# A change to a kernel

A Trainium2 kernel in raw Bass. Each change is traced through the code before it is run; then its result is given, and at the end why.

## The inputs

From the reference program:

~~~python
kernel_name = 'mk_xattn_ffn_d2_seqx_r8_77e9d5'
~~~

The reference program's inputs, by name, type and shape:

~~~text
x: float32 [4, 256, 256]
itok_BxS_13_99985: int32 [4, 256]
ctx_2048: float32 [4, 256, 256]
L0_ffn_weight: bfloat16 [256, 256]
L1_xattn_Wq: float32 [256, 256]
L1_xattn_bq: float32 [256]
L1_xattn_Wkv: float32 [256, 512]
L1_xattn_bkv: float32 [512]
L1_xattn_Wp: float32 [256, 256]
L1_xattn_bp: float32 [256]
L1_ffn_weight: float32 [256, 256]
L1_ffn_bias: float32 [256]
~~~

## The kernel

This version passes the check below. Parts that the changes do not touch are left out, as marked.

~~~python
from contextlib import ExitStack
import concourse.bass as bass
from concourse import mybir
P = 128
F32 = mybir.dt.float32
BF16 = mybir.dt.bfloat16
I16 = mybir.dt.int16
I32 = mybir.dt.int32
F16 = mybir.dt.float16
U8 = mybir.dt.uint8
ALU = mybir.AluOpType
ACT = mybir.ActivationFunctionType
AX = mybir.AxisListType
EPS = 1e-5
ROUND = 1.5 * 2.0 ** 23
E4M3_MAX = 448.0
E4M3_MIN_NORMAL = 2.0 ** -6
E4M3_ROUND = 1.5 * 2.0 ** 20
LN255 = 5.541263545158426
VOCAB = 12500
FIRST_MAINS = 3
QT_BANK = 5
KEY_PARTS = (4, 6)
NORM_AT = 4
PARTS = 3
PAIRS = 4
PT = 4
UNPACK_LAG = 6
WEIGH_LAG = 7
FILLERS = 4
HALF_UNIT = 2.0 ** 24
DIVIDE_AT = 8
def build(nc, x, tok, ctx_in, w8, wq, bq, wkv, bkv, wp, bp, wt, bt, scratch, out):
    T = x.shape[0] * x.shape[1]
    D = x.shape[2]
    NT = T // P
    NK = ctx_in.shape[0] * ctx_in.shape[1]
    KT = NK // P
    E = ctx_in.shape[0]
    C = D // P
    H = 16
    HD = D // H
    NP = H // 2
    PER = VOCAB // E
    SCALE = 1.0 / HD ** 0.5
    assert (T, D, NK, E) == (1024, 256, 1024, 4)
    x_v = x.rearrange("b s d -> (b s) d").rearrange("(p t) d -> p t d", t=NT)
    out_rows = out.rearrange("b s d -> (b s) d")
# ... lines 49 to 51 left out
    with ExitStack() as st:
        def sb(name, shape, dt=F32):
            return st.enter_context(nc.sbuf_tensor(name, shape, dt))
        def sem(name):
            return st.enter_context(nc.semaphore(name))
# ... lines 57 to 79 left out
        ctx = sb("ctx", [P, KT, D])
        ctxT = sb("ctxT", [P, C, NK])
        wkv_s = sb("wkv_s", [P, C, 2 * D])
        wq_s = sb("wq_s", [P, C, D])
# ... lines 84 to 90 left out
        identf = sb("identf", [P, P])
        identb = sb("identb", [P, P], BF16)
        onesf = sb("onesf", [P, P])
        ln255 = sb("ln255", [P, 1])
# ... lines 95 to 99 left out
        kinv = sb("kinv", [P, KT, H])
        kq = sb("kq", [P, KT, H, HD])
        krest = sb("krest", [P, KT, H, HD])
        ksplit = sb("ksplit", [P, KT * H, 4, HD], BF16)
        keysT = sb("keysT", [P, 2, NP, NK], BF16)
        vmax = sb("vmax", [P, D])
        vmaxT = sb("vmaxT", [P, C])
# ... lines 107 to 142 left out
        G = 2
        NG = NT // G
# ... lines 145 to 154 left out
        qint = ksplit[:, :, :, :].rearrange("p (t h) s d -> p t h (s d)", h=H)
        qT = kv[:, :, :].bitcast(BF16).rearrange("p t (j q) -> p t j q", q=P)
        nmax = sb("nmax", [P, 4])
        ebias = sb("ebias", [P, 4])
        PW = NK + NK // 2
        prob_low = ctx[:, :, :].rearrange("p r d -> p (r d)").bitcast(I16)[:, 0:2 * PW].rearrange("p (w x) -> p w x", x=PW)
        prob_high = ctxT[:, :, :].rearrange("p c n -> p (c n)").bitcast(I16)[:, 0:2 * PW].rearrange("p (w x) -> p w x", x=PW)
        rawT = ksplit[:, :, :, :].rearrange("p a s d -> p (a s d)").bitcast(I16)[:, 0:PAIRS * PW].rearrange(
            "p (w r q) -> p w r q", w=PAIRS, q=P)
        byteT = gates[:, :, :].rearrange("p i d -> p (i d)").bitcast(I16).rearrange("p (w b j q) -> p w b j q", w=PT, j=2, q=P)
        lsum = sb("lsum", [P, NT, H])
        linv = sb("linv", [P, H])
        att = krest[:, :, :, :].rearrange("p t h d -> p t (h d)")
        attT = sb("attT", [P, 2, 2 * C, P])
        x4 = vq
        ps = st.enter_context(nc.psum_tensor("ps", [P, 8, 512], F32))
        TRB = [4, 5]
        KVB = [6, 7, 2, 3]
        NS = 3
        PV_BANKS = [6, 7, 6]
        ld_ctx = [sem("ld_ctx0"), sem("ld_ctx1")]
        ld_x, ld_tok, ld_wkv, ld_bkv = sem("ld_x"), sem("ld_tok"), sem("ld_wkv"), sem("ld_bkv")
        ld_w8, ld_wt, ld_wq, ld_wp, ld_b = sem("ld_w8"), sem("ld_wt"), sem("ld_wq"), sem("ld_wp"), sem("ld_b")
        scattered, ld_sorted, ld_order = sem("scattered"), sem("ld_sorted"), sem("ld_order")
        stored = sem("stored")
        consts, idents = sem("consts"), sem("idents")
        dve_done, act_done, pool_done = sem("dve_done"), sem("act_done"), sem("pool_done")
        mask_ready, colsum_full, colsum_ready = sem("mask_ready"), sem("colsum_full"), sem("colsum_ready")
        ranks_full, dest_ready, rowid_ready = sem("ranks_full"), sem("dest_ready"), sem("rowid_ready")
        sched_ready, extra_ready = sem("sched_ready"), sem("extra_ready")
        ctxT_full, ctxT_by_dve, ctxT_by_act = sem("ctxT_full"), sem("ctxT_by_dve"), sem("ctxT_by_act")
        kv_full, kv_ready = sem("kv_full"), sem("kv_ready")
        wide_full, wide_used = sem("wide_full"), sem("wide_used")
        w_ready = sem("w_ready")
        sums1_ready, rstd_ready, h_ready = sem("sums1_ready"), sem("rstd_ready"), sem("h_ready")
        sums2_ready, rstd2, h2_ready = sem("sums2_ready"), sem("rstd2"), sem("h2_ready")
        sums3_ready, rstd3, h3_ready = sem("sums3_ready"), sem("rstd3"), sem("h3_ready")
        sums4_ready, rstd4, h4_ready = sem("sums4_ready"), sem("rstd4"), sem("h4_ready")
# ... lines 193 to 206 left out
        qT_full, qT_by_act = sem("qT_full"), sem("qT_by_act")
        q_turned = [sem(f"q_turned{t}") for t in range(NT)]
        s_full, max_ready, scaled_max, bias_ready = sem("s_full"), sem("max_ready"), sem("scaled_max"), sem("bias_ready")
        exp_done, unpacked, pv_done = sem("exp_done"), sem("unpacked"), sem("pv_done")
        turned = [sem(f"turned{i}") for i in range(PAIRS)]
        linv_ready, att_ready, x3b_ready = sem("linv_ready"), sem("att_ready"), sem("x3b_ready")
        attT_full, attT_ready, proj_full = sem("attT_full"), sem("attT_ready"), sem("proj_full")
        h4T_full, h4T_ready, tern_full, x4_ready = sem("h4T_full"), sem("h4T_ready"), sem("tern_full"), sem("x4_ready")
        def pair_turned(eng, t, w):
            eng.wait_ge(turned[w % PAIRS], t * (16 * (NP // PAIRS)) + 16 * (w // PAIRS + 1))
        def prob_of(w):
            return (prob_low if w % PAIRS < 2 else prob_high)[:, w % 2, :]
        def before(t, u, d=1):
            return (t, u - d) if u >= d else (t - 1, u - d + H)
        def count(t, u):
            return t * H + (u + 1)
        def first_tile(t):
            return t == 0
        def score_buffer(k, u):
            return (k * H + u) % NS
        def score_banks(k, u):
            first = 2 * score_buffer(k, u)
            return ps[:, first:first + 2, :].rearrange("p a n -> p (a n)")
        def tiles(engine, body):
            for t in range(NT):
                body(t, t % NS)
        job_list = [("main", t) for t in range(FIRST_MAINS)] + [("extra", e) for e in range(1, E)]
        job_list += [("main", t) for t in range(FIRST_MAINS, NT)]
        JOBS = len(job_list)
        def sums_step(t):
            return FIRST_MAINS + E + 1 + t // 2 if t <= FIRST_MAINS else t + E + 1
        def tiles_at(step):
            return [t for t in range(NT) if sums_step(t) == step]
        TURN_BANKS = [4, 5, 2, 3]
        PRODUCT_BANKS = [0, 1, 6, 7]
        block = st.enter_context(nc.Block())
        @block.sync
        def _(sp):
            for g in range(2):
                sp.dma_start(ctx[:, 4 * g:4 * g + 4, :], ctx_v[:, 4 * g:4 * g + 4, :]).then_inc(ld_ctx[g], 16)
            sp.dma_start(wkv_s[:, :, :], wkv.rearrange("(c p) n -> p c n", p=P)).then_inc(ld_wkv, 16)
            sp.dma_start(w8_s[:, :, :], w8.rearrange("(c p) n -> p c n", p=P)).then_inc(ld_w8, 16)
            sp.dma_start(wt_s[:, :, :], wt.rearrange("(c p) n -> p c n", p=P)).then_inc(ld_wt, 16)
            sp.dma_start(wq_s[:, :, :], wq.rearrange("(c p) n -> p c n", p=P)).then_inc(ld_wq, 16)
# ... lines 251 to 255 left out
            sp.dma_start(token_of[:, :].unsqueeze(2), sorted_v[:, :, D:D + 1].bitcast(I32),
                         allow_slow_non_contiguous=True).then_inc(ld_order, 16)
            sp.wait_ge(consts, 6)
            sp.wait_ge(klo, 1)
            for r in range(KT):
                for a in range(2):
                    sp.dma_start_transpose(keysT[:, a, :, r * P:(r + 1) * P],
                                           ksplit[:, r * H:(r + 1) * H, :, :].rearrange("p a s d -> p (a s d)")).then_inc(
                                               keys_turned[r], 16)
            def attention(t, k):
                for w in range(NP):
                    sp.wait_ge(exp_done, count(t, 2 * w + 1))
                    if not (first_tile(t) and w < PAIRS):
                        sp.wait_ge(pv_done, count(*before(t, 2 * w + 1, 2 * PAIRS)))
                    else:
                        for i in range(max(1, w * PW // NK), (w * PW + PW - 1) // NK + 1):
                            sp.wait_ge(q_turned[i], 16)
                    sp.dma_start_transpose(rawT[:, w % PAIRS, :, :], prob_of(w)).then_inc(turned[w % PAIRS], 16)
            sp.wait_ge(vals_ready, 1)
            for t in range(1, NT):
                sp.wait_ge(qint_ready, (1, 3)[t // (NT // 2)])
                sp.wait_ge(qcopy_ready, (2, 3)[t // (NT // 2)])
                sp.dma_start_transpose(qT[:, t, :, :], qint[:, t, :, :].rearrange("p h x -> p (h x)")).then_inc(q_turned[t], 16)
            sp.wait_ge(qT_full, 1)
            tiles(sp, attention)
        @block.gpsimd
        def _(pool):
            n = [0]
            def step(ins):
                n[0] += 1
                ins.then_inc(pool_done, 1)
                pool.wait_ge(pool_done, n[0])
            g = nc.gpsimd
            g.memset(identf[:, :], 0.0).then_inc(consts, 1)
            g.memset(identb[:, :], 0.0).then_inc(consts, 1)
            g.memset(onesf[:, :], 1.0).then_inc(consts, 1)
            g.memset(half[:, :], -0.5).then_inc(consts, 1)
            g.memset(ln255[:, :], LN255).then_inc(consts, 1)
            pool.wait_ge(consts, 5)
            for m in (identf, identb):
                g.affine_select(out=m[:, :], in_=m[:, :], compare_op=ALU.not_equal, fill=1.0, base=0,
                                pattern=[[-1, P]], channel_multiplier=1).then_inc(idents, 1)
# ... lines 298 to 309 left out
            def inverse_root(lo, hi, signal=None):
                step(g.tensor_scalar(vareps[:, lo:hi], mv[:, lo:hi, 1], EPS, None, ALU.add))
                root = g.tensor_tensor(rstd[:, lo:hi], vareps[:, lo:hi], half[:, 0:hi - lo], ALU.pow)
                if signal is None:
                    step(root)
                else:
                    root.then_inc(signal, 1)
            pool.wait_ge(sums1_ready, 1)
# ... lines 318 to 327 left out
            g.tensor_tensor(krest[:, :, :, :], kq[:, :, :, :],
                            kscale[:, :, :].unsqueeze(3).broadcast_to([P, KT, H, HD]), ALU.mult).then_inc(kd_ready, 1)
            pool.wait_ge(khi, 2)
            g.tensor_tensor(k3, k3, ksplit[:, :, 0, :], ALU.subtract).then_inc(krest1, 1)
# ... lines 332 to 342 left out
            for r in range(KT):
                pool.wait_ge(keys_turned[r], 32)
                for a in range(2):
                    if r + a:
                        pool.wait_ge(keys_zeroed, 2 * r + a)
                    other = slice(P // 2, P) if a == 0 else slice(0, P // 2)
                    g.memset(keysT[other, a, :, r * P:(r + 1) * P].bitcast(F32), 0.0).then_inc(keys_zeroed, 1)
            pool.wait_ge(keys_zeroed, 2 * KT)
            for k in range(2):
                pool.wait_ge(sums3_ready, k + 1)
                inverse_root(k * NT // 2, (k + 1) * NT // 2, rstd3)
            def exp_bias(t, u):
                pool.wait_ge(max_ready, count(t, u))
                if not (first_tile(t) and u < 4):
                    pool.wait_ge(exp_done, count(*before(t, u, 4)))
                slot = slice(u % 4, u % 4 + 1)
                g.tensor_scalar(ebias[:, slot], nmax[:, slot], qscale[:, t, u:u + 1], LN255,
                                ALU.mult, ALU.add).then_inc(bias_ready, 1)
            def unpack(t, u):
                pair_turned(pool, t, u // 2)
                if not (first_tile(t) and u < 2 * PT):
                    pool.wait_ge(pv_done, count(*before(t, u, 2 * PT)))
                g.tensor_copy(byteT[:, (u // 2) % PT, :, :, :],
                              rawT[:, (u // 2) % PAIRS, 0:KT // 2, :].bitcast(U8).rearrange(
                                  "p b (q j) -> p b j q", j=2)).then_inc(unpacked, 1)
            def attention(t, k):
                for u in range(H):
                    exp_bias(t, u)
                    if u % 2 == 0 and not (first_tile(t) and u < UNPACK_LAG):
                        unpack(*before(t, u, UNPACK_LAG))
            pool.wait_ge(ld_b, 48)
            for k in range(2):
                part = slice(k * NT // 2, (k + 1) * NT // 2)
                pool.wait_ge(h3_ready, (k + 1) * NT // 2)
                g.tensor_tensor(xs[:, part, :], xs[:, part, :], bp_b[:, :].unsqueeze(1).broadcast_to([P, NT // 2, D]),
                                ALU.add).then_inc(x3b_ready, 1)
            pool.wait_ge(x3b_ready, 2)
            pool.wait_ge(qinv_ready, 2)
            tiles(pool, attention)
            def fourth_root(g2):
                pool.wait_ge(sums4_ready, g2 + 1)
                inverse_root(G * g2, G * g2 + G, rstd4)
            def scatter_output(g2):
                pool.wait_ge(x4_ready, g2 + 1)
                for t in range(G * g2, G * g2 + G):
                    g.indirect_dma_start(out_rows, bass.IndirectOffsetOnAxis(ap=token_of[:, t:t + 1], axis=0),
                                         x4[:, t, :], None).then_inc(stored, 16)
# ... lines 390 to 401 left out
        def _(act):
# ... lines 403 to 411 left out
            def copy_hT(j):
                act.wait_ge(hT_full, j + 1)
                if j >= 2:
                    act.wait_ge(z_full, j - 1)
                a.copy(hT[:, j % 2, 0:C, :], ps[:, TRB[0], 0:D].rearrange("p (c q) -> p c q", c=C)).then_inc(hT_ready, 1)
            def copy_guT(j):
                act.wait_ge(guT_full, j + 1)
                if j >= 2:
                    act.wait_ge(y_full, j - 1)
                a.copy(guT[:, j % 2, :, :], ps[:, TRB[1], 0:D].rearrange("p (c q) -> p c q", c=C)).then_inc(guT_ready, 1)
            def second_norm(t):
                act.wait_ge(rstd2, t + 1)
                a.activation(hs[:, t, :], xs[:, t, :], ACT.Identity, bias=nmr[:, t:t + 1],
                             scale=rstd[:, t:t + 1]).then_inc(h2_ready, 1)
            def key_parts(s):
                k3 = krest[:, :, :, :].rearrange("p r h d -> p (r h) d")
                for i, (need, done) in enumerate(((kd_ready, khi), (krest1, kmid))):
                    if s - KEY_PARTS[i] in (0, 1):
                        rows = slice((s - KEY_PARTS[i]) * KT * H // 2, (s - KEY_PARTS[i] + 1) * KT * H // 2)
                        act.wait_ge(need, 1)
                        a.copy(ksplit[:, rows, i, :], k3[:, rows, :]).then_inc(done, 1)
# ... lines 433 to 451 left out
            def copy_h8(g):
                act.wait_ge(h8T_full, g + 1)
                if g >= 2:
                    act.wait_ge(o8_full, g - 1)
                a.copy(h8T[:, g % 2, :, :].rearrange("p c q -> p (c q)"),
                       ps[:, 6 + g % 2, :].bitcast(BF16)[:, 0:G * D]).then_inc(h8T_ready, 1)
            def scale_o8(g):
                act.wait_ge(o8_full, g + 1)
                if g >= 2:
                    act.wait_ge(x2_ready, g - 1)
                a.activation(o8[:, g % 2, :], ps[:, g % 2, :], ACT.Copy, scale=sab[:, 0:1]).then_inc(o8_ready, 1)
            copy_h8(0)
            for g in range(NG):
                if g + 1 < NG:
                    copy_h8(g + 1)
                scale_o8(g)
            def copy_group(g, full, dst, bank, free_after, signal):
                act.wait_ge(full, g + 1)
                if g >= 2:
                    act.wait_ge(free_after, g - 1)
                a.copy(dst[:, g % 2, :, :].rearrange("p c q -> p (c q)"), ps[:, bank, :]).then_inc(signal, 1)
            for g in range(NG):
                copy_group(g, h3T_full, hT, g, q_full, h3T_ready)
            for k in range(2):
                rows = slice(k * NT // 2 * H, (k + 1) * NT // 2 * H)
                act.wait_ge(qint_ready, 1 + k)
                for i in range(1 + k, PARTS):
                    a.copy(ksplit[:, rows, i, :], ksplit[:, rows, 0, :]).then_inc(qcopy_ready, 1)
                if k == 0:
                    act.wait_ge(qT_full, 1)
                    a.copy(qT[:, 0, :, :].rearrange("p j q -> p (j q)"), ps[:, QT_BANK, :].bitcast(BF16)).then_inc(qT_by_act, 1)
            def head_exp(t, k, u):
                w = u // 2
                act.wait_ge(bias_ready, count(t, u))
                if u % 2 == 0 and not (first_tile(t) and w < PAIRS):
                    pair_turned(act, *((t, w - PAIRS) if w >= PAIRS else (t - 1, w - PAIRS + NP)))
                if u % 2 == 0:
                    probs = prob_of(w)[:, 0:NK // 2].bitcast(U8).rearrange("p (b q j) -> p b q j", q=P, j=2)
                    s_in = score_banks(k, u).rearrange("p (b j q) -> p b q j", j=2, q=P)
                else:
                    probs, s_in = prob_of(w)[:, NK // 2:PW], score_banks(k, u)
                a.activation(probs, s_in, ACT.Exp,
                             bias=ebias[:, u % 4:u % 4 + 1], scale=qscale[:, t, u:u + 1],
                             accum_out=lsum[:, t, u:u + 1]).then_inc(exp_done, 1)
            def attention(t, k):
                for u in range(H):
                    head_exp(t, k, u)
            tiles(act, attention)
            def copy_att(g):
                copy_group(g, attT_full, attT, TURN_BANKS[g], proj_full, attT_ready)
            def copy_h4(g):
                copy_group(g, h4T_full, hT, TURN_BANKS[g], tern_full, h4T_ready)
            copy_att(0)
            copy_att(1)
            copy_att(2)
            copy_h4(0)
            copy_h4(1)
            copy_att(3)
            copy_h4(2)
            copy_h4(3)
        @block.vector
        def _(dve):
            v = nc.vector
            n = [0]
            def step(ins):
                n[0] += 1
                ins.then_inc(dve_done, 1)
                dve.wait_ge(dve_done, n[0])
# ... lines 520 to 530 left out
            step(v.tensor_tensor(ranks[:, :, :], ps[:, 5, 0:E * NT].rearrange("p (e t) -> p e t", e=E), mask[:, :, :],
                                 ALU.mult))
            step(v.tensor_reduce(dest_f[:, :], ranks[:, :, :].rearrange("p e t -> p t e"), AX.X, ALU.add))
            v.tensor_copy(dest[:, :], dest_f[:, :]).then_inc(dest_ready, 1)
            step(v.tensor_copy(starts[:, :], ps[:, 5, E * NT:E * NT + E]))
# ... lines 536 to 554 left out
            def wide_wait():
                wide_uses[0] += 1
                dve.wait_ge(wide_full, wide_uses[0])
            def wide_free(ins):
                ins.then_inc(wide_used, 1)
                dve.wait_ge(wide_used, wide_uses[0])
            def fp8_round(t, e, q, signal):
                step(v.tensor_scalar(e.bitcast(I32), t.bitcast(I32), 0x7F800000, None, ALU.bitwise_and))
                step(v.tensor_scalar(e, e, E4M3_MIN_NORMAL, E4M3_ROUND, ALU.max, ALU.mult))
                step(v.tensor_tensor(t, t, e, ALU.add))
                v.tensor_tensor(q, t, e, ALU.subtract).then_inc(signal, 1)
            def weights(r):
                if r == 0:
                    dve.wait_ge(ld_w8, 16)
                    v.tensor_reduce(wamax[:, :], w8_s[:, :, :], AX.XY, ALU.max,
                                    apply_absolute_value=True).then_inc(w_ready, 1)
                if r == 1:
                    wide_wait()
                    wide_free(v.tensor_reduce(w1[:, 0:1], ps[0:1, 5, 0:P], AX.X, ALU.max))
                    v.tensor_scalar(w1[:, 1:2], w1[:, 0:1], 1.0 / E4M3_MAX, 1e-12, ALU.mult, ALU.max).then_inc(w_ready, 1)
                if r == 3:
                    wide_wait()
# ... lines 577 to 584 left out
            def first_norm_sums():
                dve.wait_ge(ld_sorted, 16)
                for t in range(NT):
                    v.bn_stats(stats[:, t, :], xs[:, t, :]).then_inc(dve_done, 1)
                n[0] += NT
                dve.wait_ge(dve_done, n[0])
                for t in range(NT):
                    last = v.bn_aggr(mv[:, t, :], stats[:, t, :])
                last.then_inc(sums1_ready, 1)
# ... lines 594 to 600 left out
            dve.wait_ge(kv_ready, KT)
            kk = kv[:, :, 0:D].rearrange("p r (h d) -> p r h d", d=HD)
            dve.wait_ge(rstd_ready, 1)
            for t in range(NT):
                v.tensor_scalar(hs[:, t, :], xs[:, t, :], mv[:, t, 0:1], rstd[:, t:t + 1],
                                ALU.subtract, ALU.mult).then_inc(h_ready, 1)
            def background(s):
# ... lines 608 to 617 left out
                if s in (3, 4):
                    c = s - 3
                    v.tensor_reduce(vmax[:, c * P:(c + 1) * P], kv[:, :, D + c * P:D + (c + 1) * P].rearrange("p r c -> p c r"),
                                    AX.X, ALU.max, apply_absolute_value=True).then_inc(vmax_ready, 1)
                if s == 6:
                    wide_wait()
# ... lines 624 to 653 left out
            def largest_h(t):
                dve.wait_ge(h2_ready, t + 1)
                v.tensor_reduce(hmax[:, t:t + 1], hs[:, t, :], AX.X, ALU.max,
                                apply_absolute_value=True).then_inc(hmax_ready, 1)
            def gate(j):
                z = ps[:, j % 2, 0:D]
                dve.wait_ge(sig_ready, j + 1)
                step(v.tensor_tensor(zz[:, j % 2, :], z, sig[:, j % 2, :], ALU.mult))
                if j >= 2:
                    dve.wait_ge(guT_full, j - 1)
                v.tensor_tensor(gu[:, j % 2, :], z, zz[:, j % 2, :], ALU.mult).then_inc(gu_ready, 1)
            def add_expert(j):
                y = ps[:, 2 + j % 2, 0:D]
                dve.wait_ge(y_full, j + 1)
                kind, which = job_list[j]
                if kind == "extra":
                    dve.wait_ge(extra_ready, 2 * which)
                    row, rows_mask = xs[:, first_tiles[which - 1], :], extra_mask[:, which - 1:which]
                else:
                    row, rows_mask = xs[:, which, :], is_main[:, which:which + 1]
                v.scalar_tensor_tensor(row, y, rows_mask, row, ALU.mult, ALU.add).then_inc(y_added, 1)
                dve.wait_ge(y_added, j + 1)
            def second_sums(t):
                step(v.bn_stats(stats[:, t, :], xs[:, t, :]))
                v.bn_aggr(mv[:, t, :], stats[:, t, :]).then_inc(sums2_ready, 1)
# ... lines 679 to 692 left out
            dve.wait_ge(hmax_ready, NT)
            v.tensor_reduce(hmax1[:, :], hmax[:, :], AX.X, ALU.max).then_inc(hmax_ready, 1)
            wide_wait()
            wide_free(v.tensor_reduce(h1[:, 0:1], ps[0:1, 7, 0:P], AX.X, ALU.max))
            v.tensor_scalar(h1[:, 1:2], h1[:, 0:1], 1.0 / E4M3_MAX, 1e-12, ALU.mult, ALU.max).then_inc(hmax_ready, 1)
            wide_wait()
            wide_free(v.tensor_copy(hscale[:, :], ps[:, 7, 0:1]))
            v.tensor_tensor(sab[:, :], hscale[:, :], w8scale[:, :], ALU.mult)
            v.reciprocal(hinv[:, :], hscale[:, :]).then_inc(hinv_ready, 1)
            def tokens_of(a, g):
                return a[:, G * g:G * g + G, :].rearrange("p t d -> p (t d)")
            for g0 in range(0, NG, 2):
                pair = (g0, g0 + 1)
# ... lines 706 to 708 left out
                stages = (
                    lambda g: v.tensor_scalar(fe[:, g % 2, :].bitcast(I32), tokens_of(hs, g).bitcast(I32),
                                              0x7F800000, None, ALU.bitwise_and),
                    lambda g: v.tensor_scalar(fe[:, g % 2, :], fe[:, g % 2, :], E4M3_MIN_NORMAL, E4M3_ROUND,
                                              ALU.max, ALU.mult),
                    lambda g: v.tensor_tensor(tokens_of(hs, g), tokens_of(hs, g), fe[:, g % 2, :], ALU.add),
                )
# ... lines 716 to 726 left out
            def norm_tiles(lo, hi, signal):
                for t in range(lo, hi):
                    v.tensor_scalar(hs[:, t, :], xs[:, t, :], mv[:, t, 0:1], rstd[:, t:t + 1],
                                    ALU.subtract, ALU.mult).then_inc(signal, 1)
            def group_sums(g):
                for t in range(G * g, G * g + G):
                    v.bn_stats(stats[:, t, :], xs[:, t, :]).then_inc(dve_done, 1)
                n[0] += G
                dve.wait_ge(dve_done, n[0])
                for t in range(G * g, G * g + G):
                    last = v.bn_aggr(mv[:, t, :], stats[:, t, :])
                return last
            for g in range(NG):
                dve.wait_ge(o8_ready, g + 1)
                v.tensor_tensor(tokens_of(xs, g), tokens_of(xs, g), o8[:, g % 2, :], ALU.add).then_inc(x2_ready, 1)
                dve.wait_ge(x2_ready, g + 1)
                last = group_sums(g)
                if g % 2:
                    last.then_inc(sums3_ready, 1)
                if g == 2:
                    dve.wait_ge(h8T_full, NG)
                    dve.wait_ge(rstd3, 1)
                    norm_tiles(0, NT // 2, h3_ready)
            dve.wait_ge(rstd3, 2)
            norm_tiles(NT // 2, NT, h3_ready)
            dve.wait_ge(vn_ready, 1)
            v.tensor_scalar(vals[:, :, :], vq[:, :, :], ROUND, ROUND, ALU.add, ALU.subtract).then_inc(vals_ready, 1)
            def head_max(t, k, u):
                dve.wait_ge(s_full, count(t, u))
                if not (first_tile(t) and u < 4):
                    dve.wait_ge(bias_ready, count(*before(t, u, 4)))
                v.tensor_reduce(nmax[:, u % 4:u % 4 + 1], score_banks(k, u), AX.X, ALU.max,
                                negate=True).then_inc(max_ready, 1)
            dve.wait_ge(ld_b, 48)
            bq_g = bq_b[:, :].unsqueeze(1).broadcast_to([P, G, D])
            for k in range(2):
                for g in range(k * NG // 2, (k + 1) * NG // 2):
                    dve.wait_ge(q_full, g + 1)
                    v.tensor_tensor(qraw[:, G * g:G * g + G, :, :].rearrange("p t h d -> p t (h d)"),
                                    ps[:, 4 + g, :].rearrange("p (t d) -> p t d", d=D), bq_g,
                                    ALU.add).then_inc(qraw_ready, 1)
                dve.wait_ge(qraw_ready, (k + 1) * NG // 2)
                h2 = NT // 2
                part = slice(k * h2, (k + 1) * h2)
                step(v.tensor_reduce(qmax[:, part, :], qraw[:, part, :, :], AX.X, ALU.max, apply_absolute_value=True))
                step(v.tensor_scalar(qscale[:, part, :], qmax[:, part, :], SCALE / 127.0, 1e-8, ALU.mult, ALU.max))
                step(v.reciprocal(qinv[:, part, :], qscale[:, part, :]))
                v.tensor_scalar(qinv[:, part, :], qinv[:, part, :], SCALE, None, ALU.mult).then_inc(qinv_ready, 1)
                dve.wait_ge(qinv_ready, k + 1)
                step(v.tensor_tensor(qraw[:, part, :, :], qraw[:, part, :, :],
                                     qinv[:, part, :].unsqueeze(3).broadcast_to([P, h2, H, HD]), ALU.mult))
                if k == 0:
                    for r in range(KT):
                        dve.wait_ge(keys_turned[r], 32)
                for i in range(1 + k):
                    v.tensor_scalar(ksplit[:, k * h2 * H:(k + 1) * h2 * H, i, :],
                                    qraw[:, part, :, :].rearrange("p t h d -> p (t h) d"), ROUND, ROUND,
                                    ALU.add, ALU.subtract).then_inc(qint_ready, 1)
            def invert_sums(t):
                dve.wait_ge(exp_done, count(t, H - 1))
                v.reciprocal(linv[:, :], lsum[:, t, :]).then_inc(linv_ready, 1)
            def divide(t, k):
                dve.wait_ge(linv_ready, t + 1)
                dve.wait_ge(pv_done, count(t, H - 1))
                v.tensor_tensor(att[:, t, :].rearrange("p (h d) -> p h d", d=HD),
                                ps[:, PV_BANKS[k % NS], 0:D].rearrange("p (h d) -> p h d", d=HD),
                                linv[:, :].unsqueeze(2).broadcast_to([P, H, HD]), ALU.mult).then_inc(att_ready, 1)
            def attention(t, k):
                for u in range(H):
                    head_max(t, k, u)
                    if u == 1 and not first_tile(t):
                        invert_sums(t - 1)
                    if u == DIVIDE_AT and not first_tile(t):
                        divide(t - 1, k - 1)
            tiles(dve, attention)
            invert_sums(NT - 1)
            def fourth_norm(g):
                dve.wait_ge(rstd4, g + 1)
                norm_tiles(G * g, G * g + G, h4_ready)
                step(v.tensor_tensor(x4[:, G * g:G * g + G, :], xs[:, G * g:G * g + G, :],
                                     bt_b[:, :].unsqueeze(1).broadcast_to([P, G, D]), ALU.add))
            def add_projection(g):
                dve.wait_ge(proj_full, g + 1)
                step(v.tensor_tensor(tokens_of(xs, g), ps[:, PRODUCT_BANKS[g], :], tokens_of(xs, g), ALU.add))
                group_sums(g).then_inc(sums4_ready, 1)
            def add_ternary(g):
                dve.wait_ge(tern_full, g + 1)
                v.tensor_tensor(tokens_of(x4, g), ps[:, PRODUCT_BANKS[g], :], tokens_of(x4, g), ALU.add).then_inc(x4_ready, 1)
# ... lines 815 to 829 left out
        def _(pe):
# ... lines 831 to 834 left out
            pairs = E * NT
            m.matmul(ps[0:pairs, 4, 0:P], masks, onesf[:, :], start=True, stop=True).then_inc(colsum_full, 1)
            m.matmul(ps[:, 5, 0:pairs], tri[:, :], masks, start=True, stop=False)
            pe.wait_ge(colsum_ready, 1)
            m.matmul(ps[:, 5, 0:pairs], colsum[:, :], tri[0:pairs, 0:pairs], start=False, stop=True)
            m.matmul(ps[:, 5, pairs:pairs + E], colsum[:, :], tri[0:pairs, 0:pairs:NT], start=True,
                     stop=True).then_inc(ranks_full, 1)
            for g in range(2):
                pe.wait_ge(ld_ctx[g], 16)
# ... lines 844 to 848 left out
            def weights(r):
# ... lines 850 to 854 left out
                if r == 2:
                    pe.wait_ge(w_ready, 2)
                    pe.wait_ge(wide_used, 1)
                    m.matmul(wide[:, 0:1], onesf[0:1, :], w1[:, 1:2], start=True, stop=True).then_inc(wide_full, 1)
                if r == KT - 1:
                    pe.wait_ge(w_ready, 3)
                    pe.wait_ge(wide_used, 2)
                    for c in range(C):
                        for i in range(C):
                            last = m.transpose(wide.bitcast(BF16)[:, i * D + c * P:i * D + (c + 1) * P],
                                               w8q[:, c, i * P:(i + 1) * P], identb[:, :])
                    last.then_inc(wide_full, 1)
            pe.wait_ge(ctxT_by_dve, 2)
# ... lines 868 to 877 left out
            def expert_hT(j):
                kind, which = job_list[j]
                if kind == "extra":
                    pe.wait_ge(extra_ready, 2 * which - 1)
                    h = extra_h[:, which - 1, :]
                else:
                    pe.wait_ge(h_ready, which + 1)
                    h = hs[:, which, :]
# ... lines 886 to 889 left out
                last.then_inc(hT_full, 1)
            def expert_product(j, bank, lhs, full):
                kind, which = job_list[j]
                e = which if kind == "extra" else tile_experts[which]
                for c in range(C):
                    last = m.matmul(ps[:, bank, 0:D], lhs[:, c, :], ctxT_e[:, c, e, :], start=(c == 0), stop=(c == C - 1))
                last.then_inc(full, 1)
            def background(s):
# ... lines 898 to 902 left out
                if s == 7:
                    pe.wait_ge(vdiag_ready, 1)
                    pe.wait_ge(wide_used, 4)
                    for c in range(C):
                        last = m.matmul(ps[:, 7, c * P:(c + 1) * P], onesf[:, :], vdiag[:, c, :], start=True, stop=True)
                    last.then_inc(wide_full, 1)
                if s == JOBS + 1:
# ... lines 910 to 916 left out
            def expert_gu(j):
                pe.wait_ge(gu_ready, j + 1)
                if j >= 1:
                    pe.wait_ge(guT_ready, j)
                else:
                    pe.wait_ge(wide_used, 3)
                for c in range(C):
                    last = m.transpose(ps[:, TRB[1], c * P:(c + 1) * P], gu[:, j % 2, c * P:(c + 1) * P], identf[:, :])
                last.then_inc(guT_full, 1)
# ... lines 926 to 949 left out
            pe.wait_ge(wide_used, 7)
            m.matmul(ps[:, 7, 0:1], onesf[0:1, :], h1[:, 1:2], start=True, stop=True).then_inc(wide_full, 1)
            pe.wait_ge(wide_used, 8)
            def h8_turn(g):
                pe.wait_ge(h8_ready, g + 1)
                if g >= 2:
                    pe.wait_ge(h8T_ready, g - 1)
                h8t = ps[:, 6 + g % 2, :].bitcast(BF16)
                for c in range(G * C):
                    last = m.transpose(h8t[:, c * P:(c + 1) * P], h8[:, g % 2, c * P:(c + 1) * P], identb[:, :])
                last.then_inc(h8T_full, 1)
            def h8_product(g):
                pe.wait_ge(h8T_ready, g + 1)
                if g >= 2:
                    pe.wait_ge(o8_ready, g - 1)
                for i in range(G):
                    for c in range(C):
                        last = m.matmul(ps[:, g % 2, i * D:(i + 1) * D], h8T[:, g % 2, i * C + c, :], w8T[:, c, :],
                                        start=(c == 0), stop=(c == C - 1))
                last.then_inc(o8_full, 1)
# ... lines 970 to 975 left out
            pe.wait_ge(o8_ready, NG)
            def turn_group(g, src, bank, need, full):
                pe.wait_ge(need, G * g + G)
                for t in range(G * g, G * g + G):
                    for c in range(C):
                        k = (t % G) * C + c
                        last = m.transpose(ps[:, bank, k * P:(k + 1) * P], src[:, t, c * P:(c + 1) * P], identf[:, :])
                last.then_inc(full, 1)
            def product_group(g, lhs, w, bank, need, full):
                pe.wait_ge(need, g + 1)
                for i in range(G):
                    for c in range(C):
                        last = m.matmul(ps[:, bank, i * D:(i + 1) * D], lhs[:, g % 2, i * C + c, :], w[:, c, :],
                                        start=(c == 0), stop=(c == C - 1))
                last.then_inc(full, 1)
            for g in range(NG + 1):
                if g < NG:
                    turn_group(g, hs, g, h3_ready, h3T_full)
                if g >= 1:
                    product_group(g - 1, hT, wq_s, 4 + g - 1, h3T_ready, q_full)
            def scores(t, k, u):
                if not (first_tile(t) and u < NS):
                    pe.wait_ge(exp_done, count(*before(t, u, NS)))
                if u == 0 and not first_tile(t):
                    pe.wait_ge(q_turned[t], 16)
                bank = 2 * score_buffer(k, u)
                for b in range(2):
                    last = m.matmul(ps[:, bank + b, :], qT[:, t, u // 2, :], keysT[:, u % 2, u // 2, 512 * b:512 * b + 512],
                                    start=True, stop=True)
                last.then_inc(s_full, 1)
            pe.wait_ge(qint_ready, 1)
            pe.wait_ge(qcopy_ready, 2)
            for j in range(NP):
                last = m.transpose(ps[:, QT_BANK, :].bitcast(BF16)[:, j * P:(j + 1) * P],
                                   qint[:, 0, 2 * j:2 * j + 2, :].rearrange("p a x -> p (a x)"), identb[:, :])
            last.then_inc(qT_full, 1)
            def weigh(t, k, u, fillers=True):
                if u % 2 == 0:
                    pe.wait_ge(unpacked, t * NP + u // 2 + 1)
                else:
                    pair_turned(pe, t, u // 2)
                if u == 0 and k % NS == 0 and not first_tile(t):
                    pe.wait_ge(att_ready, t)
                if u == 0 and k % NS == 2:
                    pe.wait_ge(att_ready, t - 1)
                if fillers:
                    idle = ps[:, PV_BANKS[k % NS], D:2 * D].bitcast(BF16)
                    for i in range(FILLERS):
                        m.transpose(idle[:, i * P:(i + 1) * P], identb[:, :], identb[:, :])
                out = ps[:, PV_BANKS[k % NS], u * HD:(u + 1) * HD]
                for r in range(KT):
                    if u % 2 == 0:
                        probT = byteT[:, (u // 2) % PT, r // 2, r % 2, :]
                    else:
                        probT = rawT[:, (u // 2) % PAIRS, KT // 2 + r, :]
                    last = m.matmul(out, probT.bitcast(F16), vals[:, r, u * HD:(u + 1) * HD],
                                    start=(r == 0), stop=(r == KT - 1))
                last.then_inc(pv_done, 1)
            def attention(t, k):
                final = t == NT - 1
                for u in range(H):
                    if u + NS < H:
                        scores(t, k, u + NS)
                    elif not final:
                        scores(t + 1, k + 1, u + NS - H)
                    if u >= WEIGH_LAG:
                        weigh(t, k, u - WEIGH_LAG)
                    elif not first_tile(t):
                        weigh(t - 1, k - 1, u - WEIGH_LAG + H)
            def att_turn(g):
                turn_group(g, att, TURN_BANKS[g], att_ready, attT_full)
            def project(g):
                product_group(g, attT, wp_s, PRODUCT_BANKS[g], attT_ready, proj_full)
            def h4_turn(g):
                pe.wait_ge(attT_ready, g + 1)
                turn_group(g, hs, TURN_BANKS[g], h4_ready, h4T_full)
            def ternary(g):
                pe.wait_ge(sums4_ready, g + 1)
                product_group(g, hT, wtT, PRODUCT_BANKS[g], h4T_ready, tern_full)
            pe.wait_ge(vals_ready, 1)
            pe.wait_ge(keys_zeroed, 2 * KT)
            pe.wait_ge(qT_by_act, 1)
            for u in range(NS):
                scores(0, 0, u)
            pe.wait_ge(qraw_ready, NG)
            tiles(pe, attention)
            def late_weigh(u):
                weigh(NT - 1, NT - 1, u, fillers=False)
            pe.wait_ge(exp_done, NT * H)
            for g in range(3):
                att_turn(g)
            pe.wait_ge(scaled_wp, 1)
            project(0)
            for u in range(H - WEIGH_LAG, H - 2):
                late_weigh(u)
            project(1)
            pe.wait_ge(att_ready, NT - 1)
            project(2)
            late_weigh(H - 2)
            late_weigh(H - 1)
            h4_turn(0)
            ternary(0)
            h4_turn(1)
            att_turn(3)
            project(3)
            ternary(1)
            h4_turn(2)
            h4_turn(3)
            ternary(2)
            ternary(3)
_NAMES = ["x", "itok_BxS_13_99985", "ctx_2048", "L0_ffn_weight", "L1_xattn_Wq", "L1_xattn_bq", "L1_xattn_Wkv",
          "L1_xattn_bkv", "L1_xattn_Wp", "L1_xattn_bp", "L1_ffn_weight", "L1_ffn_bias"]
def kernel(**inputs):
    import numpy as np
    import concourse.bacc as bacc
    from concourse.bass_utils import run_bass_kernel_spmd
    nc = bacc.Bacc("TRN2", target_bir_lowering=False, num_devices=1)
    arrays, args = {}, []
    for name in _NAMES:
        a = np.ascontiguousarray(inputs[name])
        arrays[f"in_{name}"] = a
        args.append(nc.dram_tensor(f"in_{name}", a.shape, mybir.dt.from_np(a.dtype), kind="ExternalInput").ap())
    shape = inputs["x"].shape
    out = nc.dram_tensor("out_0", shape, mybir.dt.float32, kind="ExternalOutput").ap()
    scratch = nc.dram_tensor("scratch", (shape[0] * shape[1], shape[2] + 1), mybir.dt.float32, kind="Internal").ap()
    build(nc, *args, scratch, out)
    r = run_bass_kernel_spmd(nc, [arrays], core_ids=[0])
    return r.results[0]["out_0"]
~~~

## The check

Each version is built for the chip and then run in the instruction-level simulator with its race detector on. The run must end, and the outputs must be finite and agree with the reference within bounds. A version can fail by a data race, a semaphore race, a deadlock, NaN or inf, wrong values, a read of memory that it has not written, or a refusal by the build. The simulator fills memory that was never written with NaN and refuses most reads of bytes that still belong to an earlier tile.

## Change 1, to the kernel above

~~~diff
--- before.py
+++ after.py
@@ -171,7 +171,8 @@
         TRB = [4, 5]
         KVB = [6, 7, 2, 3]
         NS = 3
-        PV_BANKS = [6, 7, 6]
+        RING = 7
+        PV_BANK = 7
         ld_ctx = [sem("ld_ctx0"), sem("ld_ctx1")]
         ld_x, ld_tok, ld_wkv, ld_bkv = sem("ld_x"), sem("ld_tok"), sem("ld_wkv"), sem("ld_bkv")
         ld_w8, ld_wt, ld_wq, ld_wp, ld_b = sem("ld_w8"), sem("ld_wt"), sem("ld_wq"), sem("ld_wp"), sem("ld_b")
@@ -222,14 +223,18 @@
             return t * H + (u + 1)
         def first_tile(t):
             return t == 0
-        def score_buffer(k, u):
-            return (k * H + u) % NS
-        def score_banks(k, u):
-            first = 2 * score_buffer(k, u)
-            return ps[:, first:first + 2, :].rearrange("p a n -> p (a n)")
+        def ring_banks(t, u):
+            first = 2 * (t * H + u) % RING
+            return first, (first + 1) % RING
+        def wraps(t, u):
+            return ring_banks(t, u)[1] == 0
+        def score_banks(t, u):
+            return ps[:, 0:RING:RING - 1, :] if wraps(t, u) else ps[:, slice(*(ring_banks(t, u)[0] + i for i in (0, 2))), :]
+        def weighted(t):
+            return ps[:, PV_BANK, t % 2 * D:(t % 2 + 1) * D]
         def tiles(engine, body):
             for t in range(NT):
-                body(t, t % NS)
+                body(t, t)
         job_list = [("main", t) for t in range(FIRST_MAINS)] + [("extra", e) for e in range(1, E)]
         job_list += [("main", t) for t in range(FIRST_MAINS, NT)]
         JOBS = len(job_list)
@@ -485,11 +490,15 @@
                 act.wait_ge(bias_ready, count(t, u))
                 if u % 2 == 0 and not (first_tile(t) and w < PAIRS):
                     pair_turned(act, *((t, w - PAIRS) if w >= PAIRS else (t - 1, w - PAIRS + NP)))
-                if u % 2 == 0:
-                    probs = prob_of(w)[:, 0:NK // 2].bitcast(U8).rearrange("p (b q j) -> p b q j", q=P, j=2)
-                    s_in = score_banks(k, u).rearrange("p (b j q) -> p b q j", j=2, q=P)
+                even, odd = prob_of(w)[:, 0:NK // 2].bitcast(U8), prob_of(w)[:, NK // 2:PW]
+                s_in = score_banks(t, u)
+                if u % 2 == 0 and wraps(t, u):
+                    probs, s_in = even.rearrange("p (n j) -> p n j", j=2), s_in.rearrange("p j n -> p n j")
+                elif u % 2 == 0:
+                    probs = even.rearrange("p (b q j) -> p b q j", q=P, j=2)
+                    s_in = s_in.rearrange("p i n -> p (i n)").rearrange("p (b j q) -> p b q j", j=2, q=P)
                 else:
-                    probs, s_in = prob_of(w)[:, NK // 2:PW], score_banks(k, u)
+                    probs = odd.rearrange("p (i n) -> p i n", i=2)
                 a.activation(probs, s_in, ACT.Exp,
                              bias=ebias[:, u % 4:u % 4 + 1], scale=qscale[:, t, u:u + 1],
                              accum_out=lsum[:, t, u:u + 1]).then_inc(exp_done, 1)
@@ -755,7 +764,7 @@
                 dve.wait_ge(s_full, count(t, u))
                 if not (first_tile(t) and u < 4):
                     dve.wait_ge(bias_ready, count(*before(t, u, 4)))
-                v.tensor_reduce(nmax[:, u % 4:u % 4 + 1], score_banks(k, u), AX.X, ALU.max,
+                v.tensor_reduce(nmax[:, u % 4:u % 4 + 1], score_banks(t, u), AX.XY, ALU.max,
                                 negate=True).then_inc(max_ready, 1)
             dve.wait_ge(ld_b, 48)
             bq_g = bq_b[:, :].unsqueeze(1).broadcast_to([P, G, D])
@@ -789,7 +798,7 @@
                 dve.wait_ge(linv_ready, t + 1)
                 dve.wait_ge(pv_done, count(t, H - 1))
                 v.tensor_tensor(att[:, t, :].rearrange("p (h d) -> p h d", d=HD),
-                                ps[:, PV_BANKS[k % NS], 0:D].rearrange("p (h d) -> p h d", d=HD),
+                                weighted(t).rearrange("p (h d) -> p h d", d=HD),
                                 linv[:, :].unsqueeze(2).broadcast_to([P, H, HD]), ALU.mult).then_inc(att_ready, 1)
             def attention(t, k):
                 for u in range(H):
@@ -993,36 +1002,43 @@
                     turn_group(g, hs, g, h3_ready, h3T_full)
                 if g >= 1:
                     product_group(g - 1, hT, wq_s, 4 + g - 1, h3T_ready, q_full)
-            def scores(t, k, u):
+            def half_scores(t, u, bank):
+                i = int(bank != min(ring_banks(t, u)))
+                keys = keysT[:, u % 2, u // 2, :]
+                if u % 2 == 0 and wraps(t, u):
+                    part = keys.rearrange("p (b j q) -> p b j q", j=2, q=P)[:, :, i, :]
+                else:
+                    part = keys[:, i * NK // 2:(i + 1) * NK // 2]
+                return m.matmul(ps[:, bank, :], qT[:, t, u // 2, :], part, start=True, stop=True)
+            def first_half(t, u, fillers=True):
+                bank = ring_banks(t, u)[0]
+                if not (first_tile(t) and u <= NS):
+                    pe.wait_ge(exp_done, count(*before(t, u, NS + 1)))
+                if u == 0 and not first_tile(t):
+                    pe.wait_ge(q_turned[t], 16)
+                if fillers:
+                    idle = ps[:, bank, :].bitcast(BF16)
+                    for i in range(FILLERS):
+                        m.transpose(idle[:, i * P:(i + 1) * P], identb[:, :], identb[:, :])
+                half_scores(t, u, bank)
+            def second_half(t, u):
                 if not (first_tile(t) and u < NS):
                     pe.wait_ge(exp_done, count(*before(t, u, NS)))
-                if u == 0 and not first_tile(t):
-                    pe.wait_ge(q_turned[t], 16)
-                bank = 2 * score_buffer(k, u)
-                for b in range(2):
-                    last = m.matmul(ps[:, bank + b, :], qT[:, t, u // 2, :], keysT[:, u % 2, u // 2, 512 * b:512 * b + 512],
-                                    start=True, stop=True)
-                last.then_inc(s_full, 1)
+                half_scores(t, u, ring_banks(t, u)[1]).then_inc(s_full, 1)
             pe.wait_ge(qint_ready, 1)
             pe.wait_ge(qcopy_ready, 2)
             for j in range(NP):
                 last = m.transpose(ps[:, QT_BANK, :].bitcast(BF16)[:, j * P:(j + 1) * P],
                                    qint[:, 0, 2 * j:2 * j + 2, :].rearrange("p a x -> p (a x)"), identb[:, :])
             last.then_inc(qT_full, 1)
-            def weigh(t, k, u, fillers=True):
+            def weigh(t, k, u):
                 if u % 2 == 0:
                     pe.wait_ge(unpacked, t * NP + u // 2 + 1)
                 else:
                     pair_turned(pe, t, u // 2)
-                if u == 0 and k % NS == 0 and not first_tile(t):
-                    pe.wait_ge(att_ready, t)
-                if u == 0 and k % NS == 2:
+                if u == 0 and t >= 2:
                     pe.wait_ge(att_ready, t - 1)
-                if fillers:
-                    idle = ps[:, PV_BANKS[k % NS], D:2 * D].bitcast(BF16)
-                    for i in range(FILLERS):
-                        m.transpose(idle[:, i * P:(i + 1) * P], identb[:, :], identb[:, :])
-                out = ps[:, PV_BANKS[k % NS], u * HD:(u + 1) * HD]
+                out = weighted(t)[:, u * HD:(u + 1) * HD]
                 for r in range(KT):
                     if u % 2 == 0:
                         probT = byteT[:, (u // 2) % PT, r // 2, r % 2, :]
@@ -1032,12 +1048,12 @@
                                     start=(r == 0), stop=(r == KT - 1))
                 last.then_inc(pv_done, 1)
             def attention(t, k):
-                final = t == NT - 1
                 for u in range(H):
-                    if u + NS < H:
-                        scores(t, k, u + NS)
-                    elif not final:
-                        scores(t + 1, k + 1, u + NS - H)
+                    n = t * H + u + NS
+                    if n < NT * H:
+                        second_half(n // H, n % H)
+                    if n + 1 < NT * H:
+                        first_half((n + 1) // H, (n + 1) % H)
                     if u >= WEIGH_LAG:
                         weigh(t, k, u - WEIGH_LAG)
                     elif not first_tile(t):
@@ -1056,11 +1072,13 @@
             pe.wait_ge(keys_zeroed, 2 * KT)
             pe.wait_ge(qT_by_act, 1)
             for u in range(NS):
-                scores(0, 0, u)
+                first_half(0, u, fillers=False)
+                second_half(0, u)
             pe.wait_ge(qraw_ready, NG)
+            first_half(0, NS)
             tiles(pe, attention)
             def late_weigh(u):
-                weigh(NT - 1, NT - 1, u, fillers=False)
+                weigh(NT - 1, NT - 1, u)
             pe.wait_ge(exp_done, NT * H)
             for g in range(3):
                 att_turn(g)
@@ -1069,7 +1087,6 @@
             for u in range(H - WEIGH_LAG, H - 2):
                 late_weigh(u)
             project(1)
-            pe.wait_ge(att_ready, NT - 1)
             project(2)
             late_weigh(H - 2)
             late_weigh(H - 1)
~~~

### Trace

1. Hunks in order.
- Constants: `PV_BANKS` goes; `RING = 7`, `PV_BANK = 7`.
- Helpers: head n = 16t+u gets banks `2n % 7` and `(2n+1) % 7`; a wrap reads `ps[:, 0:7:6, :]` (banks 0 and 6); `weighted(t)` is bank 7, columns (t%2)·256 to +256; `tiles` passes k = t.
- `head_exp` (ScalarE): new views of `probs` and `s_in`, with a wrap case.
- `head_max` (VectorE): 3-D source, `AX.XY`.
- `divide` (VectorE): reads `weighted(t)`.
- TensorE: `scores` splits into `first_half` (waits `exp_done` of n−4, fillers into its score bank) and `second_half` (waits n−3, increments `s_full`); `weigh` writes `weighted(t)` and waits `att_ready >= t-1` at u = 0, t ≥ 2.
- TensorE `attention`: iteration m issues `second_half(m+3)`, `first_half(m+4)`, then `weigh`.
- Prologue: halves of heads 0 to 2, then `first_half(0, 3)` after `qraw_ready`.
- Tail: `pe.wait_ge(att_ready, NT - 1)` before `project(2)` is removed.

2. Ring reuse. Banks: n=0 (0,1), n=1 (2,3), n=2 (4,5), n=3 (6,0), n=4 (1,2), n=5 (3,4), n=6 (5,6), n=7 (0,1). For n=127, 254 % 7 = 2, so (2,3). Is a bank rewritten while its last user is still reading it? Ring position 2n was last used at 2n−7 = 2(n−4)+1, the second bank of head n−4. `first_half` waits `count(*before(t, u, NS + 1))` = n−3, which is the exp of head n−4. Position 2n+1 was last used at 2(n−3), and `second_half` waits for the exp of n−3. Check n=4: bank 1 was head 0's, wait `exp_done >= 1`; bank 2 was head 1's, wait `>= 2`. The VectorE max of a head precedes its exp through `max_ready` and `bias_ready`, so one wait covers both readers. The fillers sit after the same wait, and the `start=True` matmul then overwrites all 512 columns.

3. Prologue. Heads 0 to 2 use banks 0 to 5, the first after `qT_by_act >= 1`, which covers the read of bank 5 (`QT_BANK`). Banks 4 and 5 also hold `qraw` groups 0 and 1; `pe.wait_ge(qint_ready, 1)` follows VectorE's `qraw_ready >= 2`. `first_half(0, 3)` writes bank 6 (group 2), and `pe.wait_ge(qraw_ready, NG)` stands directly before it, which also frees bank 7 (group 3) for `weigh`. `second_half(0, 3)` has u < NS false, so it waits `exp_done >= 1` before writing bank 0.

4. Deadlock? Iteration m waits for the exp of head m twice: (m+3)−3 and (m+4)−4. That exp needs `s_full >= m+1`, incremented in iteration m−3. `s_full` is incremented once per head in order, 128 in all; the last `second_half` is n=127 at m=124. `q_turned[t]` is now waited at m = 16t−4; those transposes are issued on SP before its attention loop. No cycle forms.

5. Key order in a wrap. For odd u, `i = int(bank != min(...))` puts keys 0..511 in bank 0 and 512..1023 in bank 6. The view lists bank 0 then bank 6, and `odd` viewed as `p i n` stores natural order. For even u (first at n=10, banks (6,0)), bank j column b·128+q holds key b·256+j·128+q. Output byte 2n+j = b·256+2q+j matches the layout `(b q j)` of the other even branch. Operand steps: 6·512 = 3072 fp32 elements, within the 16-bit step; the moving operand is [128, 4, 128] with 512 columns. Values agree.

6. Bank 7: `weigh` against `divide`. VectorE runs `divide(t - 1, k - 1)` at `u == DIVIDE_AT` (8) of tile t, waiting `linv_ready >= t` and `pv_done >= count(t-1, 15)` = 16t. It reads bank 7, columns ((t−1)%2)·256. On TensorE, iteration u=6 of tile t issues `weigh(t-1, ·, 15)`, raising `pv_done` to 16t. Iteration u=7 issues `weigh(t, ·, 0)` into bank 7, columns (t%2)·256, and u=8, 9 and on continue there. What orders these writes against that read?
- t=1: the condition `t >= 2` is false, so `weigh(1, ·, 0)` has no `att_ready` wait. `divide(0)` reads columns 0..255 while TensorE writes columns 256..271.
- t=2: the wait is `att_ready >= 1`, which is `divide(0)`. That protects the bytes being overwritten (columns 0..255) but not the concurrent `divide(1)` on columns 256..511.
- t=7: the wait is `att_ready >= 6`, `divide(5)`; `divide(6)` is not covered.

Is there an indirect order? `head_max(1, 8)` precedes `divide(0)` and needs `s_full` of n=24, issued in TensorE iteration u=5. Hence `divide(0)` may start once iteration 6 completes. TensorE iteration 7 needs the exp of (1,7), iteration 8 the exp of (1,8). Both depend on maxes issued before `divide(0)`. The first dependence on a later VectorE instruction is iteration 9, through `head_max(1, 9)`. So `weigh(1,·,0)` and `weigh(1,·,1)` are unordered with `divide(0)` in either direction. Both accesses span 128 partitions of bank 7. The Trainium skill, "PSUM — Partial Sum Buffer", states that a TensorE write and a VectorE read on one bank and quadrant collide even on disjoint columns, and that the guard must be by bank rather than address. The removed code kept neighbouring tiles in banks 6 and 7 and waited `att_ready >= t` where two tiles shared bank 6. That guard is gone, and the conflict recurs for t = 1 to 7.

7. Written-bits in bank 7. Each head's group opens with `start=(r == 0)` and closes before the next begins. The clear touches bits, not data, so finished columns of the other half stay readable.

8. Tail. `att_turn(g)` waits `att_ready >= 2g+2`, after `exp_done >= 128`. `project(2)` uses `PRODUCT_BANKS[2]` = 6. The removed wait guarded `divide(6)` reading bank 6; bank 6 now holds only scores, whose last reader is covered by `exp_done >= 128`. `project(3)` writes bank 7 after `att_turn(3)`, which waits `att_ready >= 8`; the `divide` of tile 7 lies in lines left out. `late_weigh` writes bank 7 without a wait for `divide(6)`; `exp_done >= 128` does imply maxes issued after it on VectorE's FIFO queue, an indirect link met far later than step 6.

9. Weighing. Ring waits, prologue, counts and key order close, and the new operands look legal, so a refusal, deadlock or wrong values is unlikely. The fault is step 6: an unordered TensorE write and VectorE read of bank 7, present by construction and first met at tile 1. The bytes are disjoint, so the version would survive only if bank sharing went unflagged. The check counts a PSUM bank conflict as a data race, so the forecast is a failure there.

Verdict before the run: it fails with a data race (chance of passing: 14 in 100).

### Result

The version failed with a data race.

~~~text
PsumBankConflict: PSUM bank conflict (core 0): PE WRITE(ps) and the earlier DVE READ(ps) both use PSUM bank 7, partitions 0-31, and nothing orders them: the earlier instruction is DVE instruction #246 and engine PE is only synchronized with DVE instructions through #244.
Prior Instruction I-2189 : DVE TensorTensor wait:S[pv_done]>=16 out=[dt.float32@krest_set:[[2048, 128], [1, 256]]] in=[dt.float32@ps_set+3584:[[4096, 128], [1, 256]], dt.float32@linv_set:[[16, 128], [1, 16], [0, 16]]] op=AluOpType.mult  update:S[att_ready]++1
Current Instruction I-3466 :  PE Matmult wait:S[unpacked]>=9 out=[dt.float32@ps_set+3840:[[4096, 128], [1, 16]]] in=[dt.float16@vals_set:[[2048, 128], [1, 16]], dt.float16@gates_set:[[4096, 128], [1, 128]]] start_tensor_calc=True stop_tensor_calc=False tile_size=(128, 128) tile_position=(0, 0) 
~~~

## Trying a fix

Step 6 found this: the prior DVE read, `pv_done>=16` at 3584, is `divide(0)`; the current PE write, `unpacked>=9` at 3840 = 7·512+256, is `weigh(1, ·, 0)`. Its wait must count the previous tile's divide, `att_ready >= t`, from t = 1 on; that guards tiles 1 to 7.

~~~diff
--- before.py
+++ after.py
@@ -1037,6 +1037,6 @@
                 else:
                     pair_turned(pe, t, u // 2)
-                if u == 0 and t >= 2:
-                    pe.wait_ge(att_ready, t - 1)
+                if u == 0 and not first_tile(t):
+                    pe.wait_ge(att_ready, t)
                 out = weighted(t)[:, u * HD:(u + 1) * HD]
                 for r in range(KT):
~~~

Every write of tile t into bank 7 now follows `divide(t-1)`, the late ones included. No cycle is expected: that divide needs `pv_done >= 16t`, raised in TensorE iteration 6, and `head_max(t, 8)`, whose scores come in iteration 5, while the wait stands in iteration 7. The ring, its wraps and its waits are untouched. What remains is a fault in the tail that the early stop hid; bank 6 there is covered by `exp_done >= 128`. Chance of passing: 90 in 100.

The patched version passed the check.

The pass confirms that `att_ready >= t` lets the new bank layout and score ring run to the end without a deadlock (the patched version was not run on a chip). The patch cures the fault. It gives up the overlap of `weigh` of tile t with `divide(t-1)`, which one bank for both halves cannot allow. The removed wait before `project(2)` passed as part of the whole and was not tested alone.

## Why change 1 failed

The Trainium skill, "PSUM — Partial Sum Buffer", gives the deciding rule: two engines on one bank and quadrant collide even on disjoint columns. A chip would be harmed whenever the two accesses overlap in time (not run). Before the change, `PV_BANKS = [6, 7, 6]` separated most neighbours; tiles 2 and 3, and 5 and 6, shared bank 6, where `att_ready >= t` held the later write.

The trace in hindsight. Step 6 decided the case: it named `divide(0)` against the first `weigh` of tile 1, and the check flagged bank sharing on disjoint bytes, the doubt left in step 9. The failing run stopped at tile 1. The patched version ran to the end and passed, which bears out steps 2 to 5 on the ring, the prologue, the counts and the key order. The indirect link named in step 8 for `divide(6)` is now backed by the wait in `weigh` of tile 7, head 0. Step 8 left the `divide` of tile 7 to left-out lines and said so; the pass showed no fault there. No second fault appeared.

To carry over. When a change packs two alternating PSUM buffers into column halves of one bank, check that each TensorE write is ordered, directly or through other waits, before or after every VectorE read of the other half, as well as after the last reader of its own bytes. PSUM must be guarded by bank and quadrant, not by address.
